# A change to a kernel

A Trainium2 kernel in raw Bass. Each change is traced through the code before it is run; then its result is given, and at the end why.

## The inputs

From the reference program:

~~~python
kernel_name = 'mk_vit_tower_d1_tok_img1024_r4_d382f7'
~~~

The reference program's inputs, by name, type and shape:

~~~text
x: float32 [16, 3, 96, 96]
L0_tok_W: float32 [256, 768]
L0_tok_b: float32 [256]
L0_attn_ln1_w: float32 [256]
L0_attn_ln1_b: float32 [256]
L0_attn_ln2_w: float32 [256]
L0_attn_ln2_b: float32 [256]
L0_attn_att_tmk: float32 [1, 1, 256]
L0_attn_att_tmv: float32 [1, 1, 256]
L0_attn_att_tmr: float32 [1, 1, 256]
L0_attn_time_decay: float32 [256]
L0_attn_time_first: float32 [256]
L0_attn_Wk: float32 [256, 256]
L0_attn_Wv: float32 [256, 256]
L0_attn_Wr: float32 [256, 256]
L0_attn_Wo: float32 [256, 256]
L0_attn_ffn_tmk: float32 [1, 1, 256]
L0_attn_ffn_tmr: float32 [1, 1, 256]
L0_attn_Wkey: float32 [1024, 256]
L0_attn_Wrec: float32 [256, 256]
L0_attn_Wval: float32 [256, 1024]
L0_ffn_w_gate: float32 [768, 256]
L0_ffn_w_up: float32 [768, 256]
L0_ffn_w_down: float32 [256, 768]
~~~

## The kernel

This version passes the check below. Parts that the changes do not touch are left out, as marked.

~~~python
import concourse.bass as bass
from concourse import mybir
from contextlib import ExitStack
P = 128
D = 256
FB = D // P
IMGS, TOK = 16, 36
NT = IMGS * TOK
PATCH = 3 * 16 * 16
PK = PATCH // P
CH = 2
CI = IMGS // CH
CT = NT // CH
TP = TOK + 1
PW = CI * TP
HK = 1024 // P
FF = 768
FK = FF // P
QB = 32
NQB = FF * D // P // QB
LN_EPS = 1e-5
NEG = -1e38
RND = 1.5 * 2.0 ** 23
QMAX = 32767.0
TINY = 1e-12
VECS = ["L0_tok_b", "L0_attn_ln1_w", "L0_attn_ln1_b", "L0_attn_ln2_w", "L0_attn_ln2_b", "L0_attn_att_tmk",
        "L0_attn_att_tmv", "L0_attn_att_tmr", "L0_attn_time_decay", "L0_attn_time_first", "L0_attn_ffn_tmk",
        "L0_attn_ffn_tmr"]
def build(nc, patches_d, vecs_d, wtok_d, wk_d, wv_d, wr_d, wo_d, wrec_d, wkey_d, wval_d, wgate_d, wup_d,
          wdown_d, out_d):
    fp32 = mybir.dt.float32
    ALU = mybir.AluOpType
    ACT = mybir.ActivationFunctionType
    AX = mybir.AxisListType
    ctx = ExitStack()
    with ctx:
        def sb(name, *shape):
            return ctx.enter_context(nc.sbuf_tensor(name, list(shape), fp32))
        def sem(name):
            return ctx.enter_context(nc.semaphore(name))
        patches = sb("patches", P, CH, PK, CT)
        vecs = sb("vecs", P, len(VECS), FB)
        wtok = sb("wtok", P, PK, D)
        wk, wv, wr, wo, wrec = (sb(n, P, FB, D) for n in ("wk", "wv", "wr", "wo", "wrec"))
        wkey = sb("wkey", P, FB, HK * P)
        wval = sb("wval", P, HK, D)
        ffn_raw = sb("ffn_raw", P, 3, FF * D // P)
# ... lines 48 to 54 left out
        mean_w = sb("mean_w", P, P)
# ... lines 56 to 64 left out
        dev = sb("dev", P, FB, NT)
        sq = sb("sq", P, FB, NT)
        lnr = sb("lnr", P, CH, 2, CT)
        x0 = sb("x0", P, FB, NT)
        hn = sb("hn", P, FB, IMGS, TP)
        dm = sb("dm", P, FB, NT)
        xk, xv, xr = (sb(n, P, FB, NT) for n in ("xk", "xv", "xr"))
        hidden = ffn_raw[:, :, :].rearrange("p a b -> p (a b)").rearrange("p (k t) -> p k t", t=NT)
        PT = FB * IMGS * TP
        arena = sb("arena", P, 12 * PT)
        def padded(i, n=1):
            return arena[:, i * PT:(i + n) * PT].rearrange("p (b i t) -> p b i t", i=IMGS, t=TP)
        kp = padded(0)
        pp = padded(1)
        ex = [padded(2 + j) for j in range(4)]
        ex01, ex23 = padded(2, 2), padded(4, 2)
        ev = padded(6)
        aa, bb = padded(7), padded(8)
        def plain(i):
            return arena[:, i * PT:i * PT + FB * NT].rearrange("p (b t) -> p b t", t=NT)
# ... lines 85 to 87 left out
        num, den = sq, dm
        tmp = sb("tmp", P, FB, NT)
        def big(i):
            return arena[:, i * FK * NT:(i + 1) * FK * NT].rearrange("p (k t) -> p k t", t=NT)
# ... lines 92 to 97 left out
        fac = sb("fac", P, 5)
        raw = sb("raw", P, 5)
        ps = ctx.enter_context(nc.psum_tensor("ps", [P, 8, 512], fp32))
        names = (["in_patch%d" % c for c in range(CH)] + ["in_" + n for n in (
            "vecs", "wtok", "wk", "wv", "wr", "wo", "wrec", "wkey", "wval", "ffn0", "ffn1", "ffn2")] + ["stored"])
        dma = {n: sem(n) for n in names}
        zeroed, const_ready, ident_ready = sem("zeroed"), sem("const_ready"), sem("ident_ready")
        wneg_ready, wseg_ready = sem("wneg_ready"), sem("wseg_ready")
# ... lines 106 to 108 left out
        (tok_done, mean_done, var_done, k_done, v_done, r_done, o_done, rec_done, key_done, val_done) = (
            sem(n) for n in ("tok_done", "mean_done", "var_done", "k_done", "v_done", "r_done", "o_done",
                             "rec_done", "key_done", "val_done"))
        gate_done, up_done, down_done = sem("gate_done"), sem("up_done"), sem("down_done")
        h_ready, dev_ready, sq_ready, ln_ready, rstd_ready = (
            sem(n) for n in ("h_ready", "dev_ready", "sq_ready", "ln_ready", "rstd_ready"))
        norm_ready, x0_ready, hn_ready, dm_ready, mix_ready = (
            sem(n) for n in ("norm_ready", "x0_ready", "hn_ready", "dm_ready", "mix_ready"))
        kp_ready, v_ready, z_ready, abs_ready, ea_ready = (
            sem(n) for n in ("kp_ready", "v_ready", "z_ready", "abs_ready", "ea_ready"))
        pp_ready, arg01_ready, arg23_ready, diff_ready, exp01_ready, exp23_ready = (
            sem(n) for n in ("pp_ready", "arg01_ready", "arg23_ready", "diff_ready", "exp01_ready", "exp23_ready"))
        ev_ready, state_ready, n2_ready, part_ready, frac_ready = (
            sem(n) for n in ("ev_ready", "state_ready", "n2_ready", "part_ready", "frac_ready"))
        scaled_ready, lnden_ready, logq_ready, quot_ready, rw_ready = (
# ... lines 124 to 139 left out
        def cols(t, c):
            return t[:, :, c * CT:(c + 1) * CT]
        def imgs(t, c, b=None):
            t = cols(t, c) if b is None else t[:, b, c * CT:(c + 1) * CT]
            return t.rearrange("p b (i t) -> p b i t" if b is None else "p (i t) -> p i t", t=TOK)
        def now(t, c, b=None):
            s = slice(c * CI, (c + 1) * CI)
            return t[:, :, s, 1:TP] if b is None else t[:, b, s, 1:TP]
        def before(t, c, b=None):
            s = slice(c * CI, (c + 1) * CI)
            return t[:, :, s, 0:TOK] if b is None else t[:, b, s, 0:TOK]
        def run(t, c, b):
            return t[:, b, c * CI:(c + 1) * CI, :].rearrange("p i t -> p (i t)")
        def bank(n, count=1):
            return ps[:, n, 0:CT] if count == 1 else ps[:, n:n + count, 0:CT]
        def bank_imgs(n):
            return ps[:, n:n + 2, 0:CT].rearrange("p b (i t) -> p b i t", t=TOK)
        def twice(ap):
            return ap.unsqueeze(1).to_broadcast([P, FB, CT])
        TOKB, MEAN1, VAR1 = (0, 2), (4, 5), (6, 7)
        KB, VB, RB = (0, 6), (2, 0), (4, 2)
        WTB = (4, 5)
        OB, MEAN2, VAR2, RECB, KEYB, VALB = (6, 0), (2, 0), (3, 1), (4, 0), (2, 3), (6, 4)
        MEAN3, VAR3 = (6, 2), (7, 3)
        MEAN, VAR = (MEAN1, MEAN2, MEAN3), (VAR1, VAR2, VAR3)
        MXT, TOPB = 6, 7
        block = ctx.enter_context(nc.Block())
        @block.sync
        def _(sp):
            sp.dma_start(wtok[:, :, :], wtok_d).then_inc(dma["in_wtok"], 16)
            for c in range(CH):
                sp.dma_start(patches[:, c, :, :], patches_d[:, c, :, :]).then_inc(dma["in_patch%d" % c], 16)
            sp.dma_start(wk[:, :, :], wk_d).then_inc(dma["in_wk"], 16)
            sp.dma_start(wv[:, :, :], wv_d).then_inc(dma["in_wv"], 16)
            sp.dma_start(wr[:, :, :], wr_d).then_inc(dma["in_wr"], 16)
            for i, w in enumerate((wgate_d, wup_d, wdown_d)):
                sp.dma_start(ffn_raw[:, i, :], w).then_inc(dma["in_ffn%d" % i], 16)
            sp.dma_start(wo[:, :, :], wo_d).then_inc(dma["in_wo"], 16)
            sp.dma_start(wrec[:, :, :], wrec_d).then_inc(dma["in_wrec"], 16)
            sp.dma_start(wkey[:, :, :], wkey_d).then_inc(dma["in_wkey"], 16)
            sp.dma_start(wval[:, :, :], wval_d).then_inc(dma["in_wval"], 16)
            for c in range(CH):
                for m in range(FB):
                    sp.wait_ge(out_ready, FB * c + m + 1)
                    sp.dma_start(out_d[:, m, c * CT:(c + 1) * CT], x0[:, m, c * CT:(c + 1) * CT])\
                        .then_inc(dma["stored"], 16)
            sp.wait_ge(dma["stored"], 16 * CH * FB)
        @block.gpsimd
        def _(pool):
            pool.memset(ident[:, :], 0.0).then_inc(zeroed, 1)
            pool.memset(mean_w[:, :], 1.0 / D).then_inc(const_ready, 1)
            pool.memset(ones_row[:, :], 1.0).then_inc(const_ready, 1)
            pool.memset(eps1[:, :], LN_EPS).then_inc(const_ready, 1)
            pool.memset(eps2[:, :], LN_EPS * LN_EPS).then_inc(const_ready, 1)
            pool.memset(rnd[:, :], RND).then_inc(const_ready, 1)
            pool.wait_ge(zeroed, 1)
            pool.affine_select(out=ident[:, :], in_=ident[:, :], compare_op=ALU.not_equal, fill=1.0, base=0,
                               pattern=[[-1, P]], channel_multiplier=1).then_inc(ident_ready, 1)
            pool.memset(hn[:, :, :, 0:1], 0.0).then_inc(const_ready, 1)
            pool.memset(kp[:, :, :, 0:1], NEG).then_inc(const_ready, 1)
            for j in (0, 1):
                pool.memset(ex[j][:, :, :, 0:1], 0.0).then_inc(const_ready, 1)
            pool.memset(ev[:, :, :, 0:1], 0.0).then_inc(const_ready, 1)
            pool.memset(wseg[:, :, :, 0:1], NEG).then_inc(const_ready, 1)
            def weights(i):
                w3 = ffn_raw[:, i, :].rearrange("p (n q) -> p n q", q=QB)
                pool.wait_ge(binv_ready, i + 1)
                pool.tensor_tensor(w3, w3, binv[:, i, :].unsqueeze(2).to_broadcast([P, NQB, QB]),
                                   ALU.mult).then_inc(wdiv_ready, 1)
                pool.wait_ge(wround_ready, i + 1)
                pool.tensor_tensor(w3, w3, bmax[:, i, :].unsqueeze(2).to_broadcast([P, NQB, QB]),
                                   ALU.mult).then_inc(wq_ready, 1)
            def bonus(c):
                pool.wait_ge(exp23_ready, c + 1)
                pool.wait_ge(v_ready, c + 1)
                pool.tensor_tensor(imgs(tmp, c), now(ex[3], c), imgs(v, c), ALU.mult).then_inc(n2_ready, 1)
            weights(0)
            weights(1)
            bonus(0)
            weights(2)
            bonus(1)
            def hx(c):
                pool.wait_ge(x1_ready, c + 1)
                pool.tensor_tensor(cols(h, c), cols(h, c), cols(x0, c), ALU.add).then_inc(hx_ready, 1)
            def squares(c):
                for m in range(HK):
                    pool.wait_ge(relu_ready, HK * c + m + 1)
                    t = hidden[:, m, c * CT:(c + 1) * CT]
                    pool.tensor_tensor(t, t, t, ALU.mult).then_inc(hid_ready, 1)
            for c in range(CH):
                hx(c)
                squares(c)
        @block.scalar
        def _(act):
            act.dma_start(vecs[:, :, :], vecs_d).then_inc(dma["in_vecs"], 16)
            act.preload_act_table_set("natural_log_exp_and_others")
            act.wait_ge(dma["in_vecs"], 16)
            act.activation(wneg[:, :], decay, ACT.Exp).then_inc(wneg_ready, 1)
            act.wait_ge(const_ready, 5)
            def embed(c):
                act.wait_ge(tok_done, c + 1)
                for b in range(FB):
                    act.activation(h[:, b, c * CT:(c + 1) * CT], bank(TOKB[c] + b), ACT.Identity,
                                   bias=tok_b[:, b:b + 1]).then_inc(h_ready, 1)
            def square(n, c):
                act.wait_ge(dev_ready, CH * n + c + 1)
                act.activation(cols(sq, c), cols(dev, c), ACT.Square).then_inc(sq_ready, 1)
            def rstd(n, c):
                act.wait_ge(var_done, CH * n + c + 1)
                t = lnr[:, c, 0, :]
                act.activation(t, bank(VAR[n][c]), ACT.Ln, bias=eps1[:, :]).then_inc(ln_ready, 1)
                if n == 0:
                    act.activation(lnr[:, c, 1, :], bank(VAR[n][c]), ACT.Ln, bias=eps2[:, :],
                                   scale=1.0 + LN_EPS).then_inc(ln_ready, 1)
                    t = lnr[:, c, :, :]
                    act.wait_ge(ln_ready, 2 * (c + 1))
                else:
                    act.wait_ge(ln_ready, 2 * CH + CH * (n - 1) + c + 1)
                act.activation(t, t, ACT.Exp, scale=-0.5).then_inc(rstd_ready, 1)
            def affine(n, c):
                act.wait_ge(norm_ready, CH * n + c + 1)
                for b in range(FB):
                    w, o = ((ln1_w, ln1_b), (ln2_w, ln2_b))[n]
                    act.activation(now(hn, c, b), imgs(dev, c, b), ACT.Identity, bias=o[:, b:b + 1],
                                   scale=w[:, b:b + 1]).then_inc(hn_ready, 1)
            def heads(c):
                act.wait_ge(k_done, c + 1)
                act.activation(now(kp, c), bank_imgs(KB[c]), ACT.Copy).then_inc(kp_ready, 1)
                act.wait_ge(v_done, c + 1)
                act.activation(cols(v, c), bank(VB[c], 2), ACT.Copy).then_inc(v_ready, 1)
                act.wait_ge(r_done, c + 1)
                act.activation(cols(z, c), bank(RB[c], 2), ACT.Copy).then_inc(z_ready, 1)
                act.activation(cols(ea, c), bank(RB[c], 2), ACT.Abs).then_inc(abs_ready, 1)
                act.wait_ge(abs_ready, c + 1)
                act.activation(cols(ea, c), cols(ea, c), ACT.Exp, scale=-1.0).then_inc(ea_ready, 1)
            def exps(c):
                for t, asked, done in ((ex01, arg01_ready, exp01_ready), (ex23, arg23_ready, exp23_ready)):
                    act.wait_ge(asked, c + 1)
                    act.activation(now(t, c), now(t, c), ACT.Exp).then_inc(done, 1)
            def lnden(c):
                act.wait_ge(scaled_ready, c + 1)
                act.activation(cols(den, c), cols(den, c), ACT.Ln).then_inc(lnden_ready, 1)
            def quot(c):
                act.wait_ge(logq_ready, c + 1)
                act.activation(cols(den, c), cols(den, c), ACT.Exp).then_inc(quot_ready, 1)
            def weights_out(g0, g1):
                flat = ffn_w[:, :, :].rearrange("p a b -> p (a b)")
                for g in range(g0, g1):
                    act.wait_ge(wt_done, g + 1)
                    act.activation(flat[:, g * 512:(g + 1) * 512], ps[:, WTB[g % 2], :], ACT.Copy)\
                        .then_inc(wt_ready, 1)
            def soft(c):
                act.wait_ge(rec_done, c + 1)
                act.wait_ge(logq_ready, c + 1)
                act.wait_ge(scaled_ready, c + 1)
                act.activation(cols(z, c), bank(RECB[c], 2), ACT.Copy).then_inc(z_ready, 1)
                act.activation(cols(ea, c), bank(RECB[c], 2), ACT.Abs).then_inc(abs_ready, 1)
                act.wait_ge(abs_ready, CH + c + 1)
                act.activation(cols(ea, c), cols(ea, c), ACT.Exp, scale=-1.0).then_inc(ea_ready, 1)
                act.wait_ge(ea_ready, CH + c + 1)
                act.activation(cols(ea, c), cols(ea, c), ACT.Ln, bias=1.0).then_inc(soft_ready, 1)
            def recsig(c):
                act.wait_ge(logsig_ready, c + 1)
                act.activation(cols(ea, c), cols(ea, c), ACT.Exp).then_inc(recsig_ready, 1)
            def relu(c, m):
                act.wait_ge(key_done, HK * c + m + 1)
                if c == 0 and m == 0:
                    act.wait_ge(wt_done, 9)
                act.activation(hidden[:, m, c * CT:(c + 1) * CT], bank(KEYB[m % 2]), ACT.Relu)\
                    .then_inc(relu_ready, 1)
            embed(0)
            embed(1)
            square(0, 0)
            square(0, 1)
            rstd(0, 0)
            rstd(0, 1)
            affine(0, 0)
            affine(0, 1)
            heads(0)
            exps(0)
            heads(1)
            exps(1)
            weights_out(0, 3)
            lnden(0)
            quot(0)
            weights_out(3, 9)
            square(1, 0)
            rstd(1, 0)
            lnden(1)
            quot(1)
            affine(1, 0)
            soft(0)
            recsig(0)
            for m in range(HK):
                relu(0, m)
            square(1, 1)
            rstd(1, 1)
            affine(1, 1)
            soft(1)
            recsig(1)
            for m in range(4):
# ... lines 341 to 352 left out
            def evacuate(dst, done, ready, m):
                for c in range(CH):
                    act.wait_ge(done, CH * m + c + 1)
                    act.activation(dst[:, m, c * CT:(c + 1) * CT], bank((CH * m + c) % 6), ACT.Copy)\
                        .then_inc(ready, 1)
# ... lines 358 to 384 left out
        def _(dve):
            def round_weights(i):
                dve.wait_ge(dma["in_ffn%d" % i], 16)
                w3 = ffn_raw[:, i, :].rearrange("p (n q) -> p n q", q=QB)
                dve.tensor_reduce(bmax[:, i, :], w3, AX.X, ALU.max, apply_absolute_value=True)\
                    .then_inc(bmax_ready, 1)
                dve.wait_ge(bmax_ready, i + 1)
                dve.tensor_scalar(bmax[:, i, :], bmax[:, i, :], 1.0 / 7.0, TINY, ALU.mult, ALU.max)\
                    .then_inc(bscale_ready, 1)
                dve.wait_ge(bscale_ready, i + 1)
                dve.reciprocal(binv[:, i, :], bmax[:, i, :]).then_inc(binv_ready, 1)
            def round_weights2(i):
                dve.wait_ge(wdiv_ready, i + 1)
                dve.tensor_scalar(ffn_raw[:, i, :], ffn_raw[:, i, :], RND, RND, ALU.add, ALU.subtract)\
                    .then_inc(wround_ready, 1)
            def deviation(n, c):
                src = x0 if n == 1 else h
                dve.wait_ge(mean_done, CH * n + c + 1)
                dve.tensor_tensor(cols(dev, c), cols(src, c), twice(bank(MEAN[n][c])), ALU.subtract)\
                    .then_inc(dev_ready, 1)
            def normalise(n, c):
                dve.wait_ge(rstd_ready, CH * n + c + 1)
                if n == 0:
                    dve.tensor_tensor(cols(x0, c), cols(dev, c), twice(lnr[:, c, 0, :]), ALU.mult)\
                        .then_inc(x0_ready, 1)
                    dve.wait_ge(x0_ready, c + 1)
                dve.tensor_tensor(cols(dev, c), cols(dev, c), twice(lnr[:, c, 1 if n == 0 else 0, :]), ALU.mult)\
                    .then_inc(norm_ready, 1)
            def mix(n, c):
                dve.wait_ge(hn_ready, FB * (CH * n + c + 1))
                if n == 1:
                    dve.wait_ge(rw_ready, c + 1)
                dve.tensor_tensor(imgs(dm, c), now(hn, c), before(hn, c), ALU.subtract).then_inc(dm_ready, 1)
                dve.wait_ge(dm_ready, CH * n + c + 1)
                pairs = ((xk, tmk), (xv, tmv), (xr, tmr)) if n == 0 else ((xk, ftmk), (xr, ftmr))
                for dst, m in pairs:
                    for b in range(FB):
                        dve.scalar_tensor_tensor(imgs(dst, c, b), imgs(dm, c, b), m[:, b:b + 1],
                                                 before(hn, c, b), ALU.mult, ALU.add).then_inc(mix_ready, 1)
            def maxima(c):
                dve.wait_ge(kp_ready, c + 1)
                for b in range(FB):
                    dve.tensor_tensor_scan(run(pp, c, b), wseg[:, b, :, :].rearrange("p i t -> p (i t)"),
                                           run(kp, c, b), NEG, ALU.add, ALU.max).then_inc(pp_ready, 1)
                dve.wait_ge(pp_ready, FB * (c + 1))
                for b in range(FB):
                    dve.scalar_tensor_tensor(now(ex[0], c, b), before(pp, c, b), wneg[:, b:b + 1],
                                             now(pp, c, b), ALU.add, ALU.subtract)
                dve.tensor_tensor(now(ex[1], c), now(kp, c), now(pp, c), ALU.subtract).then_inc(arg01_ready, 1)
                for b in range(FB):
                    dve.scalar_tensor_tensor(now(ex[3], c, b), now(kp, c, b), first[:, b:b + 1],
                                             before(pp, c, b), ALU.add, ALU.subtract).then_inc(diff_ready, 1)
                dve.wait_ge(diff_ready, FB * (c + 1) + c)
                dve.tensor_scalar(now(ex[2], c), now(ex[3], c), 0.0, -1.0, ALU.max, ALU.mult)\
                    .then_inc(diff_ready, 1)
                dve.wait_ge(diff_ready, (FB + 1) * (c + 1))
                dve.tensor_scalar(now(ex[3], c), now(ex[3], c), 0.0, None, ALU.min).then_inc(arg23_ready, 1)
            def states(c):
                dve.wait_ge(exp01_ready, c + 1)
                dve.wait_ge(v_ready, c + 1)
                dve.tensor_tensor(now(ev, c), now(ex[1], c), imgs(v, c), ALU.mult).then_inc(ev_ready, 1)
                for b in range(FB):
                    dve.tensor_tensor_scan(run(bb, c, b), run(ex[0], c, b), run(ex[1], c, b), 0.0,
                                           ALU.mult, ALU.add).then_inc(state_ready, 1)
                dve.wait_ge(ev_ready, c + 1)
                for b in range(FB):
                    dve.tensor_tensor_scan(run(aa, c, b), run(ex[0], c, b), run(ev, c, b), 0.0,
                                           ALU.mult, ALU.add).then_inc(state_ready, 1)
            def fraction(c):
                dve.wait_ge(exp23_ready, c + 1)
                dve.wait_ge(state_ready, 2 * FB * (c + 1))
                dve.tensor_tensor(imgs(den, c), now(ex[2], c), before(bb, c), ALU.mult).then_inc(part_ready, 1)
                dve.tensor_tensor(imgs(num, c), now(ex[2], c), before(aa, c), ALU.mult).then_inc(part_ready, 1)
                dve.wait_ge(part_ready, 2 * c + 1)
                dve.tensor_tensor(imgs(den, c), imgs(den, c), now(ex[3], c), ALU.add).then_inc(frac_ready, 1)
                dve.wait_ge(n2_ready, c + 1)
                dve.wait_ge(part_ready, 2 * c + 2)
                dve.tensor_tensor(cols(num, c), cols(num, c), cols(tmp, c), ALU.add).then_inc(frac_ready, 1)
                dve.wait_ge(frac_ready, 2 * c + 1)
                dve.wait_ge(ea_ready, c + 1)
                dve.scalar_tensor_tensor(cols(den, c), cols(ea, c), 1.0, cols(den, c), ALU.add, ALU.mult)\
                    .then_inc(scaled_ready, 1)
            def logq(c):
                dve.wait_ge(lnden_ready, c + 1)
                dve.scalar_tensor_tensor(cols(den, c), cols(z, c), 0.0, cols(den, c), ALU.min, ALU.subtract)\
                    .then_inc(logq_ready, 1)
            def rwkv(c):
                dve.wait_ge(quot_ready, c + 1)
                dve.wait_ge(frac_ready, 2 * c + 2)
                dve.tensor_tensor(cols(xk, c), cols(num, c), cols(den, c), ALU.mult).then_inc(rw_ready, 1)
            def residual(c):
                dve.wait_ge(o_done, c + 1)
                dve.tensor_tensor(cols(x0, c), cols(x0, c), bank(OB[c], 2), ALU.add).then_inc(x1_ready, 1)
            def logsig(c):
                dve.wait_ge(soft_ready, c + 1)
                dve.scalar_tensor_tensor(cols(ea, c), cols(z, c), 0.0, cols(ea, c), ALU.min, ALU.subtract)\
                    .then_inc(logsig_ready, 1)
            def channel_out(c):
                dve.wait_ge(val_done, c + 1)
                dve.wait_ge(recsig_ready, c + 1)
                dve.tensor_tensor(cols(xv, c), cols(ea, c), bank(VALB[c], 2), ALU.mult).then_inc(gated_ready, 1)
                dve.wait_ge(gated_ready, c + 1)
                dve.wait_ge(hx_ready, c + 1)
                dve.tensor_tensor(cols(h, c), cols(h, c), cols(xv, c), ALU.add).then_inc(h2_ready, 1)
            dve.wait_ge(wneg_ready, 1)
            dve.tensor_scalar(wneg[:, :], wneg[:, :], -1.0, None, ALU.mult).then_inc(wneg_ready, 1)
            dve.wait_ge(wneg_ready, 2)
            dve.memset(wseg[:, :, :, 1:TP], 0.0).then_inc(wseg_ready, 1)
            dve.wait_ge(wseg_ready, 1)
            for b in range(FB):
                dve.tensor_scalar(wseg[:, b, :, 1:TP], wseg[:, b, :, 1:TP], wneg[:, b:b + 1], None, ALU.add)\
                    .then_inc(wseg_ready, 1)
            dve.wait_ge(wseg_ready, 1 + FB)
            deviation(0, 0)
            deviation(0, 1)
            round_weights(0)
            normalise(0, 0)
            normalise(0, 1)
            dve.wait_ge(const_ready, 11)
            mix(0, 0)
            mix(0, 1)
            round_weights2(0)
            round_weights(1)
            maxima(0)
            round_weights2(1)
            round_weights(2)
            states(0)
            maxima(1)
            fraction(0)
            round_weights2(2)
            logq(0)
            rwkv(0)
            states(1)
            residual(0)
            deviation(1, 0)
            fraction(1)
            logq(1)
            normalise(1, 0)
            rwkv(1)
            mix(1, 0)
            logsig(0)
            residual(1)
            deviation(1, 1)
            normalise(1, 1)
            mix(1, 1)
            logsig(1)
# ... lines 531 to 542 left out
            def reduce_max(i, count, ready, seen):
                dve.wait_ge(ready, seen)
                dve.tensor_reduce(mx1[:, i:i + 1], mx[:, i, 0:count], AX.X, ALU.max).then_inc(mx1_ready, 1)
            def core_max(i):
                dve.wait_ge(mxt_done, i + 1)
                dve.tensor_reduce(top[0:1, i:i + 1], ps[0:1, MXT, 0:P], AX.X, ALU.max).then_inc(top_ready, 1)
            steps = [0]
            def small(ins):
                steps[0] += 1
                ins.then_inc(scale_step, 1)
                dve.wait_ge(scale_step, steps[0])
            def scale(i, one):
                dve.wait_ge(topb_done, i + 1)
                if one is None:
                    small(dve.tensor_scalar(sc[:, i:i + 1], ps[:, TOPB, 0:1], 1.0 / QMAX, TINY, ALU.mult, ALU.max))
                    dve.reciprocal(fac[:, i:i + 1], sc[:, i:i + 1]).then_inc(scale_ready, 1)
                    return
                small(dve.tensor_scalar(raw[:, i:i + 1], ps[:, TOPB, 0:1], one, 1.0 / QMAX, ALU.mult, ALU.mult))
                small(dve.tensor_scalar(sc[:, i:i + 1], raw[:, i:i + 1], TINY, None, ALU.max))
                small(dve.reciprocal(isc[:, i:i + 1], sc[:, i:i + 1]))
                dve.tensor_scalar(fac[:, i:i + 1], isc[:, i:i + 1], one, None, ALU.mult).then_inc(scale_ready, 1)
# ... lines 564 to 623 left out
            for c in range(CH):
                for m in range(FB):
                    dve.wait_ge(down_done, FB * c + m + 1)
                    s = slice(c * CT, (c + 1) * CT)
                    dve.scalar_tensor_tensor(x0[:, m, s], bank(FB * c + m), sc[:, 4:5], h[:, m, s], ALU.mult,
                                             ALU.add).then_inc(out_ready, 1)
        @block.tensor
        def _(pe):
            def product(dst, w, src, m, c, blocks, rhs=None):
                for k in range(blocks):
                    r = src[:, k, c * CT:(c + 1) * CT] if rhs is None else rhs(k)
                    last = pe.matmul(dst, w[:, k, m * P:(m + 1) * P], r, start=(k == 0), stop=(k == blocks - 1))
                return last
            def embed(c):
                pe.wait_ge(dma["in_patch%d" % c], 16)
                for m in range(FB):
                    last = product(bank(TOKB[c] + m), wtok, None, m, c, PK, lambda k: patches[:, c, k, :])
                last.then_inc(tok_done, 1)
            def spread(dst, src, c):
                for k in range(FB):
                    last = pe.matmul(dst, mean_w[:, :], src[:, k, c * CT:(c + 1) * CT], start=(k == 0),
                                     stop=(k == FB - 1))
                return last
            def project(w, src, banks, done, c):
                for m in range(FB):
                    last = product(bank(banks[c] + m), w, src, m, c, FB)
                last.then_inc(done, 1)
            def heads(c):
                pe.wait_ge(mix_ready, 3 * FB * (c + 1))
                if c == 0:
                    pe.wait_ge(dma["in_wk"], 16)
                    pe.wait_ge(dma["in_wv"], 16)
                    pe.wait_ge(dma["in_wr"], 16)
                    pe.wait_ge(h_ready, FB * CH)
                    pe.wait_ge(dev_ready, CH)
                else:
                    pe.wait_ge(ln_ready, 2 * CH)
                    pe.wait_ge(kp_ready, 1)
                project(wk, xk, KB, k_done, c)
                project(wv, xv, VB, v_done, c)
                if c == 1:
                    pe.wait_ge(v_ready, 1)
                project(wr, xr, RB, r_done, c)
            def weights(i):
                pe.wait_ge(wq_ready, i + 1)
                if i == 0:
                    pe.wait_ge(ident_ready, 1)
                    pe.wait_ge(z_ready, 1)
                    pe.wait_ge(abs_ready, 1)
                kb, mb = (FB, FK) if i < 2 else (FK, FB)
                for g in range(3):
                    n = 3 * i + g
                    if n >= 2:
                        pe.wait_ge(wt_ready, n - 1)
                    for j in range(4):
                        k, m = divmod(4 * g + j, mb)
                        last = pe.transpose(ps[:, WTB[n % 2], j * P:(j + 1) * P],
                                            ffn_raw[:, i, (m * kb + k) * P:(m * kb + k + 1) * P], ident[:, :])
                    last.then_inc(wt_done, 1)
            def wkv_out(c):
                if c == 0:
                    pe.wait_ge(dma["in_wo"], 16)
                pe.wait_ge(kp_ready, CH)
                pe.wait_ge(v_ready, CH)
                pe.wait_ge(rw_ready, c + 1)
                project(wo, xk, OB, o_done, c)
            pe.wait_ge(dma["in_wtok"], 16)
            for c in range(CH):
                embed(c)
            pe.wait_ge(const_ready, 1)
            for c in range(CH):
                pe.wait_ge(h_ready, FB * (c + 1))
                spread(bank(MEAN1[c]), h, c).then_inc(mean_done, 1)
            for c in range(CH):
                pe.wait_ge(sq_ready, c + 1)
                spread(bank(VAR1[c]), sq, c).then_inc(var_done, 1)
            heads(0)
            heads(1)
            weights(0)
            weights(1)
            def norm2(c):
                pe.wait_ge(x1_ready, c + 1)
                if c == 0:
                    pe.wait_ge(z_ready, CH)
                    pe.wait_ge(abs_ready, CH)
                spread(bank(MEAN2[c]), x0, c).then_inc(mean_done, 1)
                pe.wait_ge(sq_ready, CH + c + 1)
                spread(bank(VAR2[c]), sq, c).then_inc(var_done, 1)
            def receptance(c):
                if c == 0:
                    pe.wait_ge(dma["in_wrec"], 16)
                    pe.wait_ge(wt_ready, 9)
                else:
                    pe.wait_ge(dev_ready, CH + 2)
                    pe.wait_ge(ln_ready, 3 * CH)
                pe.wait_ge(mix_ready, 3 * FB * CH + 2 * FB * (c + 1))
                project(wrec, xr, RECB, rec_done, c)
            def keys(c, m0, m1):
                if (c, m0) == (0, 0):
                    pe.wait_ge(dma["in_wkey"], 16)
                    pe.wait_ge(dev_ready, CH + 1)
                    pe.wait_ge(ln_ready, 2 * CH + 1)
                for m in range(m0, m1):
                    n = HK * c + m
                    if n >= 2:
                        pe.wait_ge(relu_ready, n - 1)
                    product(bank(KEYB[m % 2]), wkey, xk, m, c, FB).then_inc(key_done, 1)
            def values(c):
                if c == 0:
                    pe.wait_ge(dma["in_wval"], 16)
                else:
                    pe.wait_ge(z_ready, CH + 1)
                    pe.wait_ge(abs_ready, CH + 1)
                for k in range(HK):
                    pe.wait_ge(hid_ready, HK * c + k + 1)
                    for m in range(FB):
                        last = pe.matmul(bank(VALB[c] + m), wval[:, k, m * P:(m + 1) * P],
                                         hidden[:, k, c * CT:(c + 1) * CT], start=(k == 0), stop=(k == HK - 1))
                last.then_inc(val_done, 1)
            def norm3(c):
                pe.wait_ge(h2_ready, c + 1)
                if c == 1:
                    pe.wait_ge(relu_ready, HK * CH)
                spread(bank(MEAN3[c]), h, c).then_inc(mean_done, 1)
                pe.wait_ge(sq_ready, 2 * CH + c + 1)
                spread(bank(VAR3[c]), sq, c).then_inc(var_done, 1)
            wkv_out(0)
            weights(2)
            norm2(0)
            receptance(0)
            keys(0, 0, HK)
            wkv_out(1)
            norm2(1)
            values(0)
            receptance(1)
            keys(1, 0, 4)
# ... lines 760 to 763 left out
            def spread_max(i):
                pe.wait_ge(mx1_ready, i + 1)
                if i == 0:
                    pe.wait_ge(dev_ready, 3 * CH)
                    pe.wait_ge(ln_ready, 4 * CH)
                    pe.wait_ge(const_ready, 2)
                else:
                    pe.wait_ge(scale_ready, i)
                pe.transpose(ps[0:1, MXT, 0:P], mx1[:, i:i + 1], ident[:, :]).then_inc(mxt_done, 1)
                pe.wait_ge(top_ready, i + 1)
                pe.matmul(ps[:, TOPB, 0:1], ones_row[0:1, :], top[0:1, i:i + 1], start=True, stop=True)\
                    .then_inc(topb_done, 1)
            def expand(w, done, ready, before_ready):
                for m in range(FK):
                    for c in range(CH):
                        n = CH * m + c
                        if n < 6 and before_ready is not None:
                            pe.wait_ge(before_ready, CH * FK - 6 + n + 1)
                        if n >= 6:
                            pe.wait_ge(ready, n - 5)
                        if m == 0 and w is wgate:
                            pe.wait_ge(xq_ready, c + 1)
                        product(bank(n % 6), w, xk, m, c, FB).then_inc(done, 1)
# ... lines 787 to 802 left out
def kernel(**inputs):
# ... lines 804 to 806 left out
    def inner(w):
        return w.reshape(-1, P, w.shape[1]).transpose(1, 0, 2)
    def outer(w):
        return w.reshape(-1, P, w.shape[1]).transpose(1, 0, 2).reshape(P, -1)
# ... lines 811 to 824 left out
    for name, a in arrays.items():
        feeds[name + "_dram"] = np.ascontiguousarray(a)
        args.append(nc.dram_tensor(name + "_dram", a.shape, mybir.dt.float32, kind="ExternalInput").ap())
    out = nc.dram_tensor("out_dram", (P, FB, NT), mybir.dt.float32, kind="ExternalOutput").ap()
# ... lines 829 to 833 left out
~~~

## The check

Each version is built for the chip and then run in the instruction-level simulator with its race detector on. The run must end, and the outputs must be finite and agree with the reference within bounds. A version can fail by a data race, a semaphore race, a deadlock, NaN or inf, wrong values, a read of memory that it has not written, or a refusal by the build. The simulator fills memory that was never written with NaN and refuses most reads of bytes that still belong to an earlier tile.

## Change 1, to the kernel above

~~~diff
--- before.py
+++ after.py
@@ -8,6 +8,8 @@
 NT = IMGS * TOK
 PATCH = 3 * 16 * 16
 PK = PATCH // P
+WARM = 12
+PIECES = 3
 CH = 2
 CI = IMGS // CH
 CT = NT // CH
@@ -98,8 +100,9 @@
         fac = sb("fac", P, 5)
         raw = sb("raw", P, 5)
         ps = ctx.enter_context(nc.psum_tensor("ps", [P, 8, 512], fp32))
-        names = (["in_patch%d" % c for c in range(CH)] + ["in_" + n for n in (
-            "vecs", "wtok", "wk", "wv", "wr", "wo", "wrec", "wkey", "wval", "ffn0", "ffn1", "ffn2")] + ["stored"])
+        names = (["in_patch0_%d" % j for j in range(PIECES)] + ["in_wtok%d" % j for j in range(PIECES)]
+                 + ["in_patch1"] + ["in_" + n for n in (
+            "vecs", "wk", "wv", "wr", "wo", "wrec", "wkey", "wval", "ffn0", "ffn1", "ffn2")] + ["stored"])
         dma = {n: sem(n) for n in names}
         zeroed, const_ready, ident_ready = sem("zeroed"), sem("const_ready"), sem("ident_ready")
         wneg_ready, wseg_ready = sem("wneg_ready"), sem("wseg_ready")
@@ -116,8 +119,9 @@
             sem(n) for n in ("norm_ready", "x0_ready", "hn_ready", "dm_ready", "mix_ready"))
         kp_ready, v_ready, z_ready, abs_ready, ea_ready = (
             sem(n) for n in ("kp_ready", "v_ready", "z_ready", "abs_ready", "ea_ready"))
-        pp_ready, arg01_ready, arg23_ready, diff_ready, exp01_ready, exp23_ready = (
-            sem(n) for n in ("pp_ready", "arg01_ready", "arg23_ready", "diff_ready", "exp01_ready", "exp23_ready"))
+        pp_ready, arg01_ready, arg2_ready, arg3_ready, diff_ready, exp01_ready, exp23_ready = (
+            sem(n) for n in ("pp_ready", "arg01_ready", "arg2_ready", "arg3_ready", "diff_ready", "exp01_ready", "exp23_ready"))
+        num_ready = sem("num_ready")
         ev_ready, state_ready, n2_ready, part_ready, frac_ready = (
             sem(n) for n in ("ev_ready", "state_ready", "n2_ready", "part_ready", "frac_ready"))
         scaled_ready, lnden_ready, logq_ready, quot_ready, rw_ready = (
@@ -166,14 +170,17 @@
         block = ctx.enter_context(nc.Block())
         @block.sync
         def _(sp):
-            sp.dma_start(wtok[:, :, :], wtok_d).then_inc(dma["in_wtok"], 16)
-            for c in range(CH):
-                sp.dma_start(patches[:, c, :, :], patches_d[:, c, :, :]).then_inc(dma["in_patch%d" % c], 16)
+            for j in range(PIECES):
+                s = slice(j * PK // PIECES, (j + 1) * PK // PIECES)
+                sp.dma_start(wtok[:, s, :], wtok_d[:, s, :]).then_inc(dma["in_wtok%d" % j], 16)
+                sp.dma_start(patches[:, 0, s, :], patches_d[:, 0, s, :]).then_inc(dma["in_patch0_%d" % j], 16)
+            sp.dma_start(ffn_raw[:, 0, :], wgate_d).then_inc(dma["in_ffn0"], 16)
+            sp.dma_start(patches[:, 1, :, :], patches_d[:, 1, :, :]).then_inc(dma["in_patch1"], 16)
+            sp.dma_start(ffn_raw[:, 1, :], wup_d).then_inc(dma["in_ffn1"], 16)
             sp.dma_start(wk[:, :, :], wk_d).then_inc(dma["in_wk"], 16)
             sp.dma_start(wv[:, :, :], wv_d).then_inc(dma["in_wv"], 16)
             sp.dma_start(wr[:, :, :], wr_d).then_inc(dma["in_wr"], 16)
-            for i, w in enumerate((wgate_d, wup_d, wdown_d)):
-                sp.dma_start(ffn_raw[:, i, :], w).then_inc(dma["in_ffn%d" % i], 16)
+            sp.dma_start(ffn_raw[:, 2, :], wdown_d).then_inc(dma["in_ffn2"], 16)
             sp.dma_start(wo[:, :, :], wo_d).then_inc(dma["in_wo"], 16)
             sp.dma_start(wrec[:, :, :], wrec_d).then_inc(dma["in_wrec"], 16)
             sp.dma_start(wkey[:, :, :], wkey_d).then_inc(dma["in_wkey"], 16)
@@ -201,11 +208,13 @@
                 pool.memset(ex[j][:, :, :, 0:1], 0.0).then_inc(const_ready, 1)
             pool.memset(ev[:, :, :, 0:1], 0.0).then_inc(const_ready, 1)
             pool.memset(wseg[:, :, :, 0:1], NEG).then_inc(const_ready, 1)
-            def weights(i):
+            def divide(i):
                 w3 = ffn_raw[:, i, :].rearrange("p (n q) -> p n q", q=QB)
                 pool.wait_ge(binv_ready, i + 1)
                 pool.tensor_tensor(w3, w3, binv[:, i, :].unsqueeze(2).to_broadcast([P, NQB, QB]),
                                    ALU.mult).then_inc(wdiv_ready, 1)
+            def rescale(i):
+                w3 = ffn_raw[:, i, :].rearrange("p (n q) -> p n q", q=QB)
                 pool.wait_ge(wround_ready, i + 1)
                 pool.tensor_tensor(w3, w3, bmax[:, i, :].unsqueeze(2).to_broadcast([P, NQB, QB]),
                                    ALU.mult).then_inc(wq_ready, 1)
@@ -213,10 +222,22 @@
                 pool.wait_ge(exp23_ready, c + 1)
                 pool.wait_ge(v_ready, c + 1)
                 pool.tensor_tensor(imgs(tmp, c), now(ex[3], c), imgs(v, c), ALU.mult).then_inc(n2_ready, 1)
-            weights(0)
-            weights(1)
+                pool.wait_ge(n2_ready, c + 1)
+                pool.wait_ge(part_ready, 2 * c + 2)
+                pool.tensor_tensor(cols(num, c), cols(num, c), cols(tmp, c), ALU.add).then_inc(num_ready, 1)
+            def outer_norm(c):
+                pool.wait_ge(rstd_ready, c + 1)
+                pool.tensor_tensor(cols(x0, c), cols(dev, c), twice(lnr[:, c, 0, :]), ALU.mult)\
+                    .then_inc(x0_ready, 1)
+            divide(0)
+            divide(1)
+            rescale(0)
+            outer_norm(0)
+            divide(2)
+            rescale(1)
+            outer_norm(1)
+            rescale(2)
             bonus(0)
-            weights(2)
             bonus(1)
             def hx(c):
                 pool.wait_ge(x1_ready, c + 1)
@@ -237,8 +258,8 @@
             act.activation(wneg[:, :], decay, ACT.Exp).then_inc(wneg_ready, 1)
             act.wait_ge(const_ready, 5)
             def embed(c):
-                act.wait_ge(tok_done, c + 1)
                 for b in range(FB):
+                    act.wait_ge(tok_done, FB * c + b + 1)
                     act.activation(h[:, b, c * CT:(c + 1) * CT], bank(TOKB[c] + b), ACT.Identity,
                                    bias=tok_b[:, b:b + 1]).then_inc(h_ready, 1)
             def square(n, c):
@@ -260,7 +281,7 @@
                 act.wait_ge(norm_ready, CH * n + c + 1)
                 for b in range(FB):
                     w, o = ((ln1_w, ln1_b), (ln2_w, ln2_b))[n]
-                    act.activation(now(hn, c, b), imgs(dev, c, b), ACT.Identity, bias=o[:, b:b + 1],
+                    act.activation(now(hn, c, b), imgs(tmp if n == 0 else dev, c, b), ACT.Identity, bias=o[:, b:b + 1],
                                    scale=w[:, b:b + 1]).then_inc(hn_ready, 1)
             def heads(c):
                 act.wait_ge(k_done, c + 1)
@@ -272,10 +293,16 @@
                 act.activation(cols(ea, c), bank(RB[c], 2), ACT.Abs).then_inc(abs_ready, 1)
                 act.wait_ge(abs_ready, c + 1)
                 act.activation(cols(ea, c), cols(ea, c), ACT.Exp, scale=-1.0).then_inc(ea_ready, 1)
-            def exps(c):
-                for t, asked, done in ((ex01, arg01_ready, exp01_ready), (ex23, arg23_ready, exp23_ready)):
-                    act.wait_ge(asked, c + 1)
-                    act.activation(now(t, c), now(t, c), ACT.Exp).then_inc(done, 1)
+            def exps01(c):
+                act.wait_ge(arg01_ready, c + 1)
+                act.activation(now(ex01, c), now(ex01, c), ACT.Exp).then_inc(exp01_ready, 1)
+            def exps23(c):
+                act.wait_ge(diff_ready, FB * (c + 1))
+                act.activation(now(ex[2], c), now(ex[3], c), ACT.Relu).then_inc(arg2_ready, 1)
+                act.wait_ge(arg2_ready, c + 1)
+                act.activation(now(ex[3], c), now(ex[3], c), ACT.Relu, scale=-1.0).then_inc(arg3_ready, 1)
+                act.wait_ge(arg3_ready, c + 1)
+                act.activation(now(ex23, c), now(ex23, c), ACT.Exp, scale=-1.0).then_inc(exp23_ready, 1)
             def lnden(c):
                 act.wait_ge(scaled_ready, c + 1)
                 act.activation(cols(den, c), cols(den, c), ACT.Ln).then_inc(lnden_ready, 1)
@@ -308,33 +335,36 @@
                 act.activation(hidden[:, m, c * CT:(c + 1) * CT], bank(KEYB[m % 2]), ACT.Relu)\
                     .then_inc(relu_ready, 1)
             embed(0)
+            square(0, 0)
+            rstd(0, 0)
             embed(1)
-            square(0, 0)
+            affine(0, 0)
             square(0, 1)
-            rstd(0, 0)
             rstd(0, 1)
-            affine(0, 0)
             affine(0, 1)
             heads(0)
-            exps(0)
+            exps01(0)
+            exps23(0)
             heads(1)
-            exps(1)
+            exps01(1)
+            exps23(1)
             weights_out(0, 3)
             lnden(0)
             quot(0)
-            weights_out(3, 9)
+            weights_out(3, 6)
+            lnden(1)
             square(1, 0)
+            quot(1)
             rstd(1, 0)
-            lnden(1)
-            quot(1)
+            weights_out(6, 9)
             affine(1, 0)
+            square(1, 1)
+            rstd(1, 1)
             soft(0)
             recsig(0)
+            affine(1, 1)
             for m in range(HK):
                 relu(0, m)
-            square(1, 1)
-            rstd(1, 1)
-            affine(1, 1)
             soft(1)
             recsig(1)
             for m in range(4):
@@ -404,11 +434,8 @@
                     .then_inc(dev_ready, 1)
             def normalise(n, c):
                 dve.wait_ge(rstd_ready, CH * n + c + 1)
-                if n == 0:
-                    dve.tensor_tensor(cols(x0, c), cols(dev, c), twice(lnr[:, c, 0, :]), ALU.mult)\
-                        .then_inc(x0_ready, 1)
-                    dve.wait_ge(x0_ready, c + 1)
-                dve.tensor_tensor(cols(dev, c), cols(dev, c), twice(lnr[:, c, 1 if n == 0 else 0, :]), ALU.mult)\
+                dst = tmp if n == 0 else dev
+                dve.tensor_tensor(cols(dst, c), cols(dev, c), twice(lnr[:, c, 1 if n == 0 else 0, :]), ALU.mult)\
                     .then_inc(norm_ready, 1)
             def mix(n, c):
                 dve.wait_ge(hn_ready, FB * (CH * n + c + 1))
@@ -434,11 +461,6 @@
                 for b in range(FB):
                     dve.scalar_tensor_tensor(now(ex[3], c, b), now(kp, c, b), first[:, b:b + 1],
                                              before(pp, c, b), ALU.add, ALU.subtract).then_inc(diff_ready, 1)
-                dve.wait_ge(diff_ready, FB * (c + 1) + c)
-                dve.tensor_scalar(now(ex[2], c), now(ex[3], c), 0.0, -1.0, ALU.max, ALU.mult)\
-                    .then_inc(diff_ready, 1)
-                dve.wait_ge(diff_ready, (FB + 1) * (c + 1))
-                dve.tensor_scalar(now(ex[3], c), now(ex[3], c), 0.0, None, ALU.min).then_inc(arg23_ready, 1)
             def states(c):
                 dve.wait_ge(exp01_ready, c + 1)
                 dve.wait_ge(v_ready, c + 1)
@@ -457,10 +479,7 @@
                 dve.tensor_tensor(imgs(num, c), now(ex[2], c), before(aa, c), ALU.mult).then_inc(part_ready, 1)
                 dve.wait_ge(part_ready, 2 * c + 1)
                 dve.tensor_tensor(imgs(den, c), imgs(den, c), now(ex[3], c), ALU.add).then_inc(frac_ready, 1)
-                dve.wait_ge(n2_ready, c + 1)
-                dve.wait_ge(part_ready, 2 * c + 2)
-                dve.tensor_tensor(cols(num, c), cols(num, c), cols(tmp, c), ALU.add).then_inc(frac_ready, 1)
-                dve.wait_ge(frac_ready, 2 * c + 1)
+                dve.wait_ge(frac_ready, c + 1)
                 dve.wait_ge(ea_ready, c + 1)
                 dve.scalar_tensor_tensor(cols(den, c), cols(ea, c), 1.0, cols(den, c), ALU.add, ALU.mult)\
                     .then_inc(scaled_ready, 1)
@@ -470,7 +489,7 @@
                     .then_inc(logq_ready, 1)
             def rwkv(c):
                 dve.wait_ge(quot_ready, c + 1)
-                dve.wait_ge(frac_ready, 2 * c + 2)
+                dve.wait_ge(num_ready, c + 1)
                 dve.tensor_tensor(cols(xk, c), cols(num, c), cols(den, c), ALU.mult).then_inc(rw_ready, 1)
             def residual(c):
                 dve.wait_ge(o_done, c + 1)
@@ -495,36 +514,36 @@
                 dve.tensor_scalar(wseg[:, b, :, 1:TP], wseg[:, b, :, 1:TP], wneg[:, b:b + 1], None, ALU.add)\
                     .then_inc(wseg_ready, 1)
             dve.wait_ge(wseg_ready, 1 + FB)
+            round_weights(0)
+            round_weights(1)
+            round_weights2(0)
             deviation(0, 0)
+            normalise(0, 0)
+            dve.wait_ge(const_ready, 11)
+            round_weights2(1)
+            mix(0, 0)
             deviation(0, 1)
-            round_weights(0)
-            normalise(0, 0)
+            round_weights(2)
             normalise(0, 1)
-            dve.wait_ge(const_ready, 11)
-            mix(0, 0)
             mix(0, 1)
-            round_weights2(0)
-            round_weights(1)
+            round_weights2(2)
             maxima(0)
-            round_weights2(1)
-            round_weights(2)
             states(0)
             maxima(1)
             fraction(0)
-            round_weights2(2)
+            states(1)
             logq(0)
             rwkv(0)
-            states(1)
+            fraction(1)
             residual(0)
+            logq(1)
             deviation(1, 0)
-            fraction(1)
-            logq(1)
+            rwkv(1)
             normalise(1, 0)
-            rwkv(1)
+            residual(1)
             mix(1, 0)
+            deviation(1, 1)
             logsig(0)
-            residual(1)
-            deviation(1, 1)
             normalise(1, 1)
             mix(1, 1)
             logsig(1)
@@ -634,10 +653,15 @@
                     r = src[:, k, c * CT:(c + 1) * CT] if rhs is None else rhs(k)
                     last = pe.matmul(dst, w[:, k, m * P:(m + 1) * P], r, start=(k == 0), stop=(k == blocks - 1))
                 return last
-            def embed(c):
-                pe.wait_ge(dma["in_patch%d" % c], 16)
-                for m in range(FB):
-                    last = product(bank(TOKB[c] + m), wtok, None, m, c, PK, lambda k: patches[:, c, k, :])
+            def embed(c, m):
+                for k in range(PK):
+                    if c == 0 and m == 0 and k * PIECES % PK == 0:
+                        pe.wait_ge(dma["in_wtok%d" % (k * PIECES // PK)], 16)
+                        pe.wait_ge(dma["in_patch0_%d" % (k * PIECES // PK)], 16)
+                    if c == 1 and m == 0 and k == 0:
+                        pe.wait_ge(dma["in_patch1"], 16)
+                    last = pe.matmul(bank(TOKB[c] + m), wtok[:, k, m * P:(m + 1) * P], patches[:, c, k, :],
+                                     start=(k == 0), stop=(k == PK - 1))
                 last.then_inc(tok_done, 1)
             def spread(dst, src, c):
                 for k in range(FB):
@@ -649,20 +673,25 @@
                     last = product(bank(banks[c] + m), w, src, m, c, FB)
                 last.then_inc(done, 1)
             def heads(c):
-                pe.wait_ge(mix_ready, 3 * FB * (c + 1))
                 if c == 0:
                     pe.wait_ge(dma["in_wk"], 16)
+                    pe.wait_ge(h_ready, FB * CH)
+                else:
+                    pe.wait_ge(ln_ready, 2 * CH)
+                pe.wait_ge(mix_ready, 3 * FB * c + FB)
+                project(wk, xk, KB, k_done, c)
+                if c == 0:
                     pe.wait_ge(dma["in_wv"], 16)
+                else:
+                    pe.wait_ge(kp_ready, 1)
+                pe.wait_ge(mix_ready, 3 * FB * c + 2 * FB)
+                project(wv, xv, VB, v_done, c)
+                if c == 0:
                     pe.wait_ge(dma["in_wr"], 16)
-                    pe.wait_ge(h_ready, FB * CH)
                     pe.wait_ge(dev_ready, CH)
                 else:
-                    pe.wait_ge(ln_ready, 2 * CH)
-                    pe.wait_ge(kp_ready, 1)
-                project(wk, xk, KB, k_done, c)
-                project(wv, xv, VB, v_done, c)
-                if c == 1:
                     pe.wait_ge(v_ready, 1)
+                pe.wait_ge(mix_ready, 3 * FB * (c + 1))
                 project(wr, xr, RB, r_done, c)
             def weights(i):
                 pe.wait_ge(wq_ready, i + 1)
@@ -687,26 +716,36 @@
                 pe.wait_ge(v_ready, CH)
                 pe.wait_ge(rw_ready, c + 1)
                 project(wo, xk, OB, o_done, c)
-            pe.wait_ge(dma["in_wtok"], 16)
-            for c in range(CH):
-                embed(c)
-            pe.wait_ge(const_ready, 1)
-            for c in range(CH):
+            def warm(count):
+                for _ in range(count):
+                    pe.matmul(ps[:, 7, 0:P], mean_w[:, :], mean_w[:, :], start=True, stop=True)
+            def mean1(c):
                 pe.wait_ge(h_ready, FB * (c + 1))
                 spread(bank(MEAN1[c]), h, c).then_inc(mean_done, 1)
-            for c in range(CH):
+            def var1(c):
                 pe.wait_ge(sq_ready, c + 1)
                 spread(bank(VAR1[c]), sq, c).then_inc(var_done, 1)
+            pe.wait_ge(const_ready, 1)
+            warm(WARM)
+            embed(0, 0)
+            embed(0, 1)
+            embed(1, 0)
+            mean1(0)
+            embed(1, 1)
+            var1(0)
+            mean1(1)
+            var1(1)
             heads(0)
             heads(1)
             weights(0)
             weights(1)
-            def norm2(c):
+            def mean2(c):
                 pe.wait_ge(x1_ready, c + 1)
                 if c == 0:
                     pe.wait_ge(z_ready, CH)
                     pe.wait_ge(abs_ready, CH)
                 spread(bank(MEAN2[c]), x0, c).then_inc(mean_done, 1)
+            def var2(c):
                 pe.wait_ge(sq_ready, CH + c + 1)
                 spread(bank(VAR2[c]), sq, c).then_inc(var_done, 1)
             def receptance(c):
@@ -747,13 +786,16 @@
                 spread(bank(MEAN3[c]), h, c).then_inc(mean_done, 1)
                 pe.wait_ge(sq_ready, 2 * CH + c + 1)
                 spread(bank(VAR3[c]), sq, c).then_inc(var_done, 1)
+            weights(2)
             wkv_out(0)
-            weights(2)
-            norm2(0)
+            mean2(0)
+            wkv_out(1)
+            var2(0)
+            mean2(1)
             receptance(0)
-            keys(0, 0, HK)
-            wkv_out(1)
-            norm2(1)
+            keys(0, 0, 2)
+            var2(1)
+            keys(0, 2, HK)
             values(0)
             receptance(1)
             keys(1, 0, 4)
~~~

### Trace

1. Hunks in order.
   - Constants `WARM`, `PIECES`; the wtok and patch 0 loads are split into three pieces, with new DMA semaphores.
   - `arg23_ready` becomes `arg2_ready` and `arg3_ready`; `num_ready` is added.
   - SP issue order: ffn0, patch1, ffn1, wk, wv, wr, ffn2.
   - Pool: `weights` splits into `divide` and `rescale`; `bonus` also adds `tmp` into `num`; new `outer_norm` writes `x0`.
   - ACT: per-block `embed` waits; `affine(0, c)` reads `tmp`; `exps` splits into `exps01` and `exps23` with Relu; the call order changes, and `weights_out` is cut into (0,3), (3,6), (6,9).
   - DVE: `normalise(0, c)` writes `tmp`; two `maxima` steps and the `num` add are removed; the call order changes.
   - PE: `embed(c, m)`, finer waits in `heads`, `warm` into bank 7, norm1 and norm2 split into mean and var; `weights(2)` now precedes `wkv_out(0)`.

2. Loads. With PK = 6 and PIECES = 3, the slices are 0:2, 2:4, 4:6. `k * PIECES % PK == 0` holds at k = 0, 2, 4, selecting pieces 0, 1, 2. Each piece has its own semaphore, waited at 16. Block m = 1 and chunk 1 follow those waits on PE. Every byte is covered.

3. Embedding and norm1. Banks are 0..3 for TOKB, 4 and 5 for MEAN1, 6 and 7 for VAR1. `warm` writes bank 7 from `mean_w` after `const_ready` reaches 1, and the later user of bank 7 is PE itself. `tok_done` counts 1..4, matching `FB * c + b + 1`. Could PE and ACT block each other? PE runs embed(0,0), embed(0,1), embed(1,0), mean1(0) (h_ready 2), embed(1,1), var1(0) (sq_ready 1). ACT runs embed(0), square(0,0), rstd(0,0), embed(1). rstd(0,0) needs var_done 1, and everything before var1(0) on PE needs only embed(0) and DVE's deviation(0,0). That stage advances.

4. Pool against DVE. DVE starts round_weights(0), round_weights(1), round_weights2(0). Pool's divide(0) needs binv_ready 1, divide(1) needs 2, rescale(0) needs wround_ready 1. outer_norm(0) needs rstd_ready 1. divide(2) needs binv_ready 3, from round_weights(2) after mix(0,0) and deviation(0,1). mix(0,0) needs hn_ready 2 from affine(0,0), which needs norm_ready 1 from DVE's own earlier normalise(0,0). round_weights2(2) needs wdiv_ready 3, and divide(2) is already behind round_weights(2). Pool's rescale(2) then gets wround_ready 3. No cycle appears here.

5. New accesses to `tmp` and `x0`. Is `tmp` overwritten by `bonus(c)` before `affine(0, c)` has read it? bonus waits exp23_ready c+1, which descends from diff_ready, kp_ready, k_done, mix_ready and hn_ready, the increment of that affine. Ordered. The removed `x0_ready` wait: `residual(0)` follows `rwkv(0)`, which waits `num_ready`, raised by a Pool instruction later than outer_norm(0). The Trainium skill's GPSIMD page says the cores are not mutually synchronised, yet each core takes its instructions in turn and completion needs all eight, so the later completion covers the earlier writes.

6. `exps23`. diff_ready is now 2 per chunk, and the wait is `FB * (c + 1)` = 2, then 4. ex[2] = relu(d), ex[3] = relu(-d), and Exp with scale -1 gives exp(-max(d,0)) and exp(min(d,0)), as the removed DVE lines did. The arg2 and arg3 waits order the in-place steps. All operands are SBUF on ACT.

7. `heads` on PE. mix_ready 2, 4, 6 for chunk 0 and 8, 10, 12 for chunk 1 match the pair order xk, xv, xr. Banks: 0 and 1 after h_ready 4, 4 and 5 after dev_ready 2, 6 and 7 after ln_ready 4, 0 and 1 again after kp_ready 1, 2 and 3 after v_ready 1. Each reuse follows its reader.

8. Weight transposes against `weights_out`. PE's `weights(i)` has n = 3i + g and `if n >= 2: pe.wait_ge(wt_ready, n - 1)`. Waits are n = 2: 1; n = 5: 4; n = 6: 5; n = 7: 6; n = 8: 7. ACT raises wt_ready once per g.
   - weights_out(0,3) brings it to 3, then lnden(0) and quot(0) need scaled_ready 1 and logq_ready 1. DVE reaches logq(0) after states(1), needing only heads and exps, which are done. These pass.
   - weights_out(3,6) needs wt_done 4..6. PE supplies the sixth at n = 5 with wt_ready 4, so wt_ready reaches 6.
   - At n = 6 and n = 7 PE passes on wt_ready 5 and 6. At n = 8 it needs 7.

   Who makes wt_ready 7? Only g = 6, in `weights_out(6, 9)`.

9. What stands before it on ACT: `lnden(1)`, `square(1, 0)`, `quot(1)`, `rstd(1, 0)`, then `weights_out(6, 9)`. lnden(1) needs scaled_ready 2 from fraction(1), which DVE issues after rwkv(0); rwkv(0) needs quot_ready 1 and num_ready 1, both available. ACT therefore reaches square(1,0): `act.wait_ge(dev_ready, CH * n + c + 1)` = 3.

   dev_ready stands at 2 after deviation(0,0) and deviation(0,1). The third increment is deviation(1,0). On DVE it follows `residual(0)`, which has `dve.wait_ge(o_done, c + 1)` = 1. o_done comes from `wkv_out(0)` on PE, and deviation(1,0) itself also needs mean_done 3 from `mean2(0)`.

   The changed PE order is weights(0), weights(1), `weights(2)`, `wkv_out(0)`, `mean2(0)`. PE is still inside weights(2) at n = 8.

10. Cycle: PE waits wt_ready 7, which ACT raises only after square(1,0); ACT waits dev_ready 3; DVE waits o_done 1 in residual(0); o_done lies behind PE's wait. Can anything else raise one of these? wt_ready is raised only in weights_out, dev_ready in deviation, and o_done in wkv_out, among printed lines. The left-out ACT lines 341 to 352 lie after soft(1) and the left-out DVE calls after logsig(1), so they cannot run sooner. In the passing version all of `weights_out(3, 9)` preceded square(1,0), and wkv_out(0) preceded weights(2), so both sides of this cycle were open.

   Could TensorE get round it by its reordering? The Trainium skill's TensorE page states that only LDWEIGHTS is pulled ahead and MATMULs stay in program order. A sequencer wait on PE also stands before the later projection. The cycle does not depend on timing.

11. Remaining places, briefly. The later order mean2(1), receptance(0), keys(0,0,2), var2(1) feeds rstd(1,1) before soft(0): keys 0 and 1 carry no relu wait, and logsig(0) precedes normalise(1,1) on DVE while soft(0) needs only rec_done 1. That part would advance if it were reached.

12. Weighing. No race or value fault was found in the stages before the stall, and sums of space grow by nothing that matters. The forecast is a hang on every schedule: PE at the ninth transpose group, ACT at square(1,0), DVE at residual(0).

Verdict before the run: it deadlocks (chance of passing: 3 in 100).

### Result

The version deadlocked.

~~~text
DeadlockException: Deadlock detected!
simulate(): machine quiescent with 40 timeline(s) still parked — deadlock:
  core 0 I-125: parked on SemWait { wait: SyncWait { sync_type: semaphore, id: 178, ant_name: Some("x1_ready"), wait_mode: sem_ge_imm, wait_value: Some(1), wait_reg: None }, receive_overhead_ns: 35 }
  core 0 I-248: parked on SemWait { wait: SyncWait { sync_type: semaphore, id: 146, ant_name: Some("dev_ready"), wait_mode: sem_ge_imm, wait_value: Some(3), wait_reg: None }, receive_overhead_ns: 8 }
[cut]
~~~

## Trying a fix

Steps 8 to 10 found it: `dev_ready` 3 is `square(1, 0)`'s wait on ACT, and `x1_ready` 1 fits Pool's `hx(0)`, starved by `residual(0)`; the message is cut before any `wt_ready` entry. `weights_out(6, 9)` must precede `square(1, 0)`, which keeps the new PE order.

~~~diff
--- before.py
+++ after.py
@@ -354,8 +354,8 @@
             weights_out(3, 6)
             lnden(1)
+            weights_out(6, 9)
             square(1, 0)
             quot(1)
             rstd(1, 0)
-            weights_out(6, 9)
             affine(1, 0)
             square(1, 1)
~~~

`weights(2)` needs only `wq_ready` 3 and earlier groups' `wt_ready`, so ACT can raise 7 to 9 and PE reaches `wkv_out(0)`. `lnden(1)` still stands first and needs no later PE work. Counts and space are unchanged. The later crossing, `var2(1)` before `rstd(1, 1)` and `soft(0)`, advances on recount. The main risk is a race hidden by the stall, such as the removed `x0_ready` wait, though `num_ready` appears to cover it. Chance of passing: 87 in 100.

The patched version passed the check.

The pass confirms that PE's groups 7 to 9 and the later order advance, with no second fault. The patch cures the fault; it gives up only running `square(1, 0)`, `quot(1)` and `rstd(1, 0)` ahead of those copies, and was not run on a chip. The cause's "must precede" holds only for the new PE order: by the code, `weights(2)` after `var2(0)` would also open the cycle.

## Why change 1 failed

The deciding rule comes from the code: an engine's stream stops at its own wait, so an increment placed behind a wait cannot help to satisfy that wait. By the code, putting only `wkv_out(0)` back ahead of `weights(2)` would still stall: `deviation(1, 0)` also needs `mean_done` 3 from `mean2(0)`, which would still stand behind `weights(2)`. A chip would hang too (not run): the Trainium skill's page on debugging hangs names unsatisfiable semaphore waits as a cause.

The trace in hindsight. The forecast was right. Steps 8 to 10 decided it, and their counts hold on recount.

Step 3 is false where it says "everything before var1(0) on PE needs only embed(0) and DVE's deviation(0,0)". PE also waits there for `const_ready` 1, the wtok and patch 0 pieces and `in_patch1`; `deviation(0, 0)` enters through var1(0)'s own `sq_ready` 1. None of these depends on the stalled stage.

Step 11 is false where it says "soft(0) needs only rec_done 1": `soft(0)` also waits for `logq_ready` 1 and `scaled_ready` 1, which `logq(0)` and `fraction(0)` raise before the stall.

To carry over. When a change moves a wait or an increment within an engine's stream, count the semaphore value that each affected wait needs and follow every wait standing before the increment that supplies it, across all engines.
